# A change to a kernel

A Trainium2 kernel in raw Bass. Each change is traced through the code before it is run; then its result is given, and at the end why.

## The inputs

From the reference program:

~~~python
kernel_name = 'mk_flamingo_gated_d4_seqx_r8_41e615'
~~~

The reference program's inputs, by name, type and shape:

~~~text
x: float32 [4, 256, 256]
ctx_1024: float32 [4, 256, 128]
fside_BxSx2_0: float32 [4, 256, 2]
fside_BxS2xS2_0: float32 [4, 256, 256]
g_xattn: float32 [4]
g_ffn: float32 [4]
L0_xattn_in_proj_w: float32 [256, 128]
L0_xattn_conv_w: float32 [256, 4]
L0_xattn_conv_b: float32 [256]
L0_xattn_x_proj_w: float32 [40, 256]
L0_xattn_dt_proj_w: float32 [256, 8]
L0_xattn_dt_proj_b: float32 [256]
L0_xattn_A_log: float32 [256, 16]
L0_xattn_D: float32 [256]
L0_ffn_A: float32 [8, 64, 256]
L0_ffn_B: float32 [8, 256, 64]
L0_ffn_Wr: float32 [8, 256]
L0_ffn_br: float32 [8]
L1_xattn_Wq: float32 [256, 2048]
L1_xattn_Wk: float32 [128, 2048]
L1_xattn_Wv: float32 [128, 2048]
L1_xattn_Wo: float32 [2048, 256]
L1_xattn_gq: float32 [128]
L1_xattn_gk: float32 [128]
L1_ffn_w_gate: float32 [1024, 256]
L1_ffn_w_up: float32 [1024, 256]
L1_ffn_w_down: float32 [256, 1024]
L2_xattn_Wq: float32 [256, 256]
L2_xattn_Wkv: float32 [128, 512]
L2_xattn_Wout: float32 [256, 256]
L2_xattn_bout: float32 [256]
L2_ffn_gate_w: float32 [8, 256]
L2_ffn_w_up: float32 [8, 1024, 256]
L2_ffn_w_down: float32 [8, 256, 512]
L3_ffn_gate_w: float32 [256, 768]
L3_ffn_up_w: float32 [256, 768]
L3_ffn_down_w: float32 [768, 256]
L3_ffn_gate_scale: float32 [768]
L3_ffn_up_scale: float32 [768]
L3_ffn_down_scale: float32 [256]
~~~

## The kernel

This version passes the check below. Parts that the changes do not touch are left out, as marked.

~~~python
from contextlib import ExitStack
import numpy as np
import concourse.bass as bass
from concourse import mybir
ALU = mybir.AluOpType
ACT = mybir.ActivationFunctionType
AX = mybir.AxisListType
F32 = mybir.dt.float32
BF16 = mybir.dt.bfloat16
F16 = mybir.dt.float16
P = 128
NB, SEQ, DM = 4, 256, 256
NT = NB * SEQ // P
NTOK = NB * SEQ
DC = DM // P
CTX = 128
HALF = 512
# ... lines 18 to 29 left out
class Core:
    def __init__(self, nc, ctx, dram):
        self.nc, self.dram = nc, dram
        sb = lambda name, shape, dt=F32: ctx.enter_context(nc.sbuf_tensor(name, shape, dt))
        self.X = sb("X", [P, NT, DM])
        self.xn = sb("xn", [P, NT, DM])
        self.xnT = sb("xnT", [P, DC, NTOK])
        self.stats = sb("stats", [P, NT, 6])
        self.meanvar = sb("meanvar", [P, NT, 2])
        self.rstd = sb("rstd", [P, NT])
# ... lines 40 to 44 left out
        self.bank = ctx.enter_context(nc.psum_tensor("bank", [P, 8, HALF], F32))
        self.past = []
        self.xn_rows, self.x_rows = (nc.dram_tensor(n, [NTOK + P, DM], F32).ap() for n in ("moe_xn_rows", "moe_x_rows"))
        self.dump_zero = nc.alloc_semaphore(name="dump_zero")
        self.blank = sb("blank", [P, DM])
    def hold_ternary(self, ctx):
        sb = lambda name, shape, dt=F32: ctx.enter_context(self.nc.sbuf_tensor(name, shape, dt))
# ... lines 52 to 54 left out
        sb = lambda name, shape, dt=F32: ctx.enter_context(self.nc.sbuf_tensor(name, shape, dt))
# ... lines 56 to 65 left out
        sb = lambda name, shape, dt=F32: ctx.enter_context(self.nc.sbuf_tensor(name, shape, dt))
        self.wup, self.wdn = sb("wup", [P, 8, DC * 2 * HALF]), sb("wdn", [P, 8, HALF // P * DM])
    def hold_rounded(self, ctx):
        sb = lambda name, shape, dt=F32: ctx.enter_context(self.nc.sbuf_tensor(name, shape, dt))
# ... lines 70 to 77 left out
class Stage:
    def __init__(self, core, name):
        self.core, self.nc, self.name = core, core.nc, name
# ... lines 81 to 95 left out
    def sb(self, name, shape, dt=F32):
        return self.stack.enter_context(self.nc.sbuf_tensor(f"{self.name}_{name}", shape, dt))
# ... lines 98 to 100 left out
    def look_ahead(self):
        self.ahead_stats, self.ahead_aggr, self.ahead_root = (self.sem(n) for n in ("ahead_stats", "ahead_aggr", "ahead_root"))
    def ahead_stats_of(self, dve, tiles):
        c = self.core
        for t in tiles:
            dve.bn_stats(c.stats[:, t, :], c.X[:, t, :]).then_inc(self.ahead_stats, 1)
    def ahead_aggr_of(self, dve, tiles):
        c = self.core
        for t in tiles:
            dve.wait_ge(self.ahead_stats, t + 1)
            dve.bn_aggr(c.meanvar[:, t, :], c.stats[:, t, :]).then_inc(self.ahead_aggr, 1)
    def ahead_roots(self, act):
        c = self.core
        for h in range(2):
            cols = slice(h * NT // 2, (h + 1) * NT // 2)
            act.wait_ge(self.ahead_aggr, (h + 1) * NT // 2)
            act.activation(c.rstd[:, cols], c.meanvar[:, cols, 1], ACT.Sqrt, bias=c.eps[:, 0:1]).then_inc(self.ahead_root, 1)
    def ahead_reciprocal(self, dve, h):
        cols = slice(h * NT // 2, (h + 1) * NT // 2)
        dve.wait_ge(self.ahead_root, h + 1)
        dve.reciprocal(self.core.rstd[:, cols], self.core.rstd[:, cols])
    def normalise_vector(self, dve):
        c = self.core
        for t in range(NT):
            dve.tensor_scalar(c.xn[:, t, :], c.X[:, t, :], c.meanvar[:, t, 0:1], c.rstd[:, t:t + 1],
                              ALU.subtract, ALU.mult).then_inc(self.xn_ready, 1)
    def norm_vector(self, dve, complete=None):
# ... lines 128 to 137 left out
        for h, tiles in enumerate(halves):
# ... lines 139 to 142 left out
            for t in tiles:
                dve.tensor_scalar(c.xn[:, t, :], c.X[:, t, :], c.meanvar[:, t, 0:1], c.rstd[:, t:t + 1],
                                  ALU.subtract, ALU.mult).then_inc(self.xn_ready, 1)
# ... lines 146 to 153 left out
    def norm_root_half(self, act, h):
# ... lines 155 to 157 left out
        act.activation(c.rstd[:, cols], c.meanvar[:, cols, 1], ACT.Sqrt, bias=c.eps[:, 0:1]).then_inc(self.root_done, 1)
# ... lines 159 to 161 left out
    def norm_bring(self, act):
        c = self.core
        for h in range(2):
            act.wait_ge(self.turned, 4 * (h + 1))
            for k in range(DC):
                act.copy(c.xnT[:, k, h * HALF:(h + 1) * HALF], c.bank[:, 2 * k + h, :]).then_inc(self.xnT_ready, 1)
    def norm_scalar(self, act):
        self.norm_root(act)
        self.norm_bring(act)
# ... lines 171 to 179 left out
def stage_ssm(core):
    nc, d = core.nc, core.dram
    NS, TAPS, DR = 16, 4, 8
    CC = 2
    XR = 2 * NS + DR
# ... lines 185 to 193 stand in the diff
        starts = np.cumsum((0,) + widths).tolist()
        conv_w, conv_b, dt_b, skip, a_log, w_x = (chan[:, :, a:a + w] for a, w in zip(starts, widths))
        raw_gates = s.sb("raw_gates", [P, 8])
        a_neg = s.sb("a_neg", [P, CC, NS])
        w_dt2, w_xT = s.sb("w_dt2", [DR, CC * P]), s.sb("w_xT", [DR, CC * P])
# ... lines 199 to 205 stand in the diff
        b_row = s.sb("b_row", [P, NROW, NTOK])
        drive = s.sb("drive", [P, NDRIVE, NTOK])
# ... lines 208 to 224 stand in the diff
        gate = core.gates[:, 0:1]
# ... lines 226 to 238 stand in the diff
            @block.sync
            def _(sp):
                sp.dma_start(w_in[:, :], d["l0x_in"]).then_inc(S["in_s"], 16)
# ... lines 242 to 250 left out
                for rows in (core.xn_rows, core.x_rows):
                    sp.dma_start(rows[NTOK:NTOK + P, :], core.blank[:, :]).then_inc(core.dump_zero, 16)
                sp.wait_ge(S["rows_ready"], 1)
                sp.dma_start(b_spill, x_rows[0:NS, :]).then_inc(S["b_spilled"], 16)
# ... lines 255 to 268 stand in the diff
                                         ctxT[:, h * HALF:(h + 1) * HALF], start=True, stop=True)
                    last.then_inc(S["in_done"], 1)
                def steps_in(o, k):
                    for h in range(2):
                        last = pe.matmul(bank[:, DT_BANK[o] + h, :], w_c[:, k, o * P:(o + 1) * P],
                                         u[:, k, h * HALF:(h + 1) * HALF], start=k == 0, stop=k == CC - 1,
                                         skip_group_check=True)
                    if k == CC - 1:
                        last.then_inc(S["dt_done"], 1)
                pe.wait_ge(S["blank_set"], 1)
                keep_busy(5)
                pe.wait_ge(S["in_s"], 2 * 16)
                for k in range(CC):
# ... lines 282 to 299 left out
                for h in range(2):
                    for k in range(CC):
                        last = pe.matmul(bank[0:2 * NS, 2 + h, :], w_x[:, k, 0:2 * NS], u[:, k, h * HALF:(h + 1) * HALF],
                                         start=k == 0, stop=k == CC - 1, skip_group_check=True)
                last.then_inc(S["rows_done"], 1)
                pe.wait_ge(S["diag_ready"], CC)
                def skip_term(r):
                    for t in (2 * r, 2 * r + 1):
                        for k in range(CC):
                            at = t % 2 * DM + k * P
                            pe.matmul(bank[:, 4 + r, at:at + P], u[:, k, t * P:(t + 1) * P], skip_diag[:, k, :],
                                      start=t % 2 == 0 and k == 0, stop=False, skip_group_check=True)
                skip_term(0)
                skip_term(1)
                pe.wait_ge(S["rows_ready"], 1)
                for t in range(NT):
# ... lines 316 to 337 stand in the diff
                    last.then_inc(S["turned_round"], 1)
# ... lines 339 to 350 stand in the diff
                    act.wait_ge(S["in_done"], k + 1)
                    act.activation(two(conv[:, k, :]), bank[:, 2 * k:2 * k + 2, :], ACT.Identity,
                                   scale=conv_w[:, k, TAPS - 1:TAPS]).then_inc(S["tapped"], 1)
                def input_of(k):
                    act.wait_ge(S["conv_done"], k + 1)
                    act.activation(u[:, k, :], conv[:, k, :], ACT.Silu, bias=conv_b[:, k, :]).then_inc(S["u_ready"], 1)
                act.preload_act_table_set("silu_and_others")
                act.wait_ge(S["w_s"], 2 * 16)
                for k in range(CC):
                    tap(k)
                act.wait_ge(S["x_turned"], 1)
                act.copy(w_xT[:, :], bank[0:DR, 4, 0:CC * P]).then_inc(S["w_xT_ready"], 1)
                act.wait_ge(S["chained"], 1)
                act.copy(w_c[:, :, :], bank[:, 5, :].rearrange("p (k n) -> p k n", k=CC)).then_inc(S["w_c_ready"], 1)
                input_of(0)
# ... lines 366 to 403 stand in the diff
                    if n == 0:
                        act.wait_ge(S["delta_ready"], k + 1)
                    if i >= 2:
                        act.wait_ge(S["scanned"], i - 1)
                    act.activation(batches(bank[:, h, :])[:, :, 1:SEQ], batches(delta[:, k, h * HALF:(h + 1) * HALF])[:, :, 1:SEQ],
                                   ACT.Exp, scale=a_neg[:, k, n:n + 1]).then_inc(S["decay_ready"], 1)
                def weigh(n, r):
                    act.wait_ge(S["turned_round"], place[n, r] + 1)
                    await_count(act, S["gathered"], 4 * n + r - NSEEN + 1)
                    if (n, r) == (0, 0):
                        act.wait_ge(S["c_ready"], 1)
                    for j in range(2):
                        last = act.activation(seen[:, (4 * n + r) % NSEEN, j * DM:(j + 1) * DM],
# ... lines 417 to 443 stand in the diff
                pool.wait_ge(S["w_s"], 2 * 16)
                pool.wait_ge(S["ident_s"], 16)
# ... lines 446 to 474 stand in the diff
                def chain(ins):
                    steps[0] += 1
                    ins.then_inc(S["step"], 1)
# ... lines 478 to 484 stand in the diff
                    raw = bank[:, 2 * k:2 * k + 2, :].rearrange("p h (b n) -> p (h b) n", b=2)
                    for back in range(1, TAPS):
                        j = TAPS - 1 - back
                        late = out[:, :, back:SEQ]
                        ins = dve.scalar_tensor_tensor(late, raw[:, :, 0:SEQ - back], conv_w[:, k, j:j + 1], late, ALU.mult, ALU.add)
# ... lines 490 to 494 left out
                    dve.bn_stats(core.stats[:, t, :], core.X[:, t, :]).then_inc(s.stats_done, 1)
                for t in range(NT):
                    dve.wait_ge(s.stats_done, t + 1)
# ... lines 498 to 530 stand in the diff
                    dve.tensor_tensor_scan(state[:, n % 2, k, half], bank[:, h, :], drive[:, m % NDRIVE, half], 0.0,
                                           ALU.mult, ALU.add).then_inc(S["scanned"], 1)
                def weigh(n, r):
                    dve.wait_ge(S["turned_round"], place[n, r] + 1)
                    await_count(dve, S["gathered"], 4 * n + r - NSEEN + 1)
                    if n == 0:
                        dve.wait_ge(S["c_ready"], 1)
                    dve.tensor_tensor(two(seen[:, (4 * n + r) % NSEEN, :]), two(bank[:, ring((n, r)), :]),
                                      c_cols[:, n, 2 * r:2 * r + 2].unsqueeze(2).to_broadcast([P, 2, DM]), ALU.mult
                                      ).then_inc(S["dve_emptied"], 1)
                for n in range(NS):
                    for i in range(4 * n, 4 * n + 4):
# ... lines 543 to 556 stand in the diff
    chain(dve.tensor_tensor(rank, rank, rank8, ALU.mult))
    chain(dve.tensor_reduce(top, rank, AX.X, ALU.max))
    chain(dve.tensor_tensor(hot, rank, wide(top), ALU.is_equal))
def stage_lora_moe(core):
    nc, d = core.nc, core.dram
    NE, RANK = 8, 64
    ER = NE * RANK
    JC = ER // P
    with core.stage("lora") as s:
        wA, wB, wR = s.sb("wA", [P, DC, ER]), s.sb("wB", [P, JC, DM]), s.sb("wR", [P, DC, 32])
        bias, rank8 = s.sb("bias", [P, NE]), s.sb("rank8", [P, NE])
        lg, e8, rank, hot = (s.sb(n, [P, NT, NE]) for n in ("lg", "e8", "rank", "hot"))
        m1, emax, top, total, coef = (s.sb(n, [P, NT]) for n in ("m1", "emax", "top", "total", "coef"))
# ... lines 570 to 572 left out
        NW = DC * BIT_FF
        raw = [s.sb("raw0", [P, NW]), s.sb("raw1", [P, NW]), core.raw_in]
# ... lines 575 to 579 left out
        sums, sums_out = s.sem("sums"), s.sem("sums_out")
        loaded, padded, l_summed, l_brought, logits, shifted, exps, chained = (s.sem(n) for n in (
            "loaded", "padded", "l_summed", "l_brought", "logits", "shifted", "exps", "chained"))
        core.vo_in = s.sem("vo_in")
# ... lines 584 to 588 left out
        bank = core.bank
        lgp = bank[:, 4, 0:2 * P].rearrange("p (h j r) -> p j h r", h=2, j=4)[:, :, :, 0:NE]
        gate = core.gates[:, 4:5]
        with nc.Block() as block:
# ... lines 593 to 612 left out
            def _(pe):
# ... lines 614 to 628 left out
                def turn(t):
                    pe.wait_ge(masked, t + 1)
                    if t >= 2:
                        pe.wait_ge(hT_ready, t - 1)
                    for j in range(JC):
                        last = pe.transpose(bank[:, 2 + t % 2, j * P:(j + 1) * P], hm[:, t % 2, j * P:(j + 1) * P],
                                            core.ident[:, :])
                    last.then_inc(h_turned, 1)
# ... lines 637 to 649 left out
                for t in range(NT):
# ... lines 651 to 658 left out
                    if t == 3:
                        pe.wait_ge(sums, 3)
# ... lines 661 to 663 left out
            def _(act):
                junk = core.wvo[:, :, :].rearrange("p h n -> p (h n)")
                wk_flat, ctxT_flat = core.wk_half[:, 0, :, :].rearrange("p h n -> p (h n)"), core.ctxT_half[:, 0, :]
                def weigh(src, kind, k):
                    cols = slice(k * NTOK, (k + 1) * NTOK)
                    act.wait_ge(sizes_clear, 1)
                    await_count(act, weighed, (0, 2, 3)[kind] + k)
                    act.activation(junk[:, cols], src[:, cols], ACT.Square, scale=2.0 ** -20,
                                   accum_out=sizes[:, 4 * kind + k:4 * kind + k + 1]).then_inc(weighed, 1)
# ... lines 673 to 679 stand in the diff
                act.activation(e8[:, :, :], lg[:, :, :], ACT.Exp).then_inc(exps, 1)
                for t in range(NT):
                    act.wait_ge(h_turned, t + 1)
                    if t >= 2:
                        act.wait_ge(out_done, t - 1)
                    act.copy(hmT[:, t % 2, :, :], bank[:, 2 + t % 2, :]).then_inc(hT_ready, 1)
                    if t == 1:
                        act.wait_ge(half_in[0], 16)
                        weigh(core.wk_in, 0, 0)
                    if t == 2:
                        weigh(core.wk_in, 0, 1)
# ... lines 691 to 700 left out
                    if t == 6:
                        act.wait_ge(sized, 1)
                        act.activation(core.half_power[:, :], size[:, :], ACT.Sqrt, scale=2.0 ** 40).then_inc(rooted, 1)
# ... lines 704 to 714 left out
            def _(dve):
                links = [0]
                def chain(ins):
# ... lines 718 to 724 stand in the diff
                dve.wait_ge(logits, 1)
                chain(dve.tensor_tensor(lg[:, :, :].rearrange("p (j h) e -> p j h e", h=2), lgp,
                                        bias[:, :].unsqueeze(1).unsqueeze(1).to_broadcast([P, NT // 2, 2, NE]), ALU.add))
                chain(dve.tensor_reduce(m1[:, :], lg[:, :, :], AX.X, ALU.max))
                dve.tensor_tensor(lg[:, :, :], lg[:, :, :], wide(m1[:, :]), ALU.subtract).then_inc(shifted, 1)
# ... lines 730 to 732 left out
                one_hot_max(dve, s, chain, e8[:, :, :], emax[:, :], mid(rank8[:, :]), rank[:, :, :], top[:, :], hot[:, :, :])
# ... lines 734 to 740 left out
                def half_scales():
                    power, scale = core.half_power[:, :], core.half_scale[:, :]
# ... lines 743 to 746 left out
                    dve.tensor_scalar(scale, scale, HALF_TOP, None, ALU.mult).then_inc(half_ready, 1)
# ... lines 748 to 785 left out
def stage_attention_16(core):
    nc, d = core.nc, core.dram
    NH, HD = 16, 128
# ... lines 789 to 792 left out
    with core.stage("a16") as s:
# ... lines 794 to 809 left out
        bias = s.sb("bias", [P, 2, 2])
# ... lines 811 to 821 left out
        S = {n: s.sem(n) for n in names}
        bank = core.bank
        gate = core.gates[:, 1:2]
# ... lines 825 to 835 left out
        with nc.Block() as block:
# ... lines 837 to 850 left out
            def _(pe):
# ... lines 852 to 956 left out
                def turn(n, j):
                    i = 2 * n + j
                    pe.wait_ge(S["p_ready"], i + 1)
                    await_count(pe, S["pT_ready"], i)
                    for kc in range(2):
                        for q in range(2):
                            last = pe.transpose(bank[:, 4, kc * SEQ + q * P:kc * SEQ + (q + 1) * P],
                                                prob[:, j, q, kc * P:(kc + 1) * P], core.ident[:, :])
                    last.then_inc(S["p_turned"], 1)
# ... lines 966 to 975 left out
                def out(n, m, j):
# ... lines 977 to 982 left out
                    for q in range(2):
                        for a, b in THREE:
                            last = pe.matmul(bank[:, j, q * DM:(q + 1) * DM], mix_half[:, a, j, q * P:(q + 1) * P],
                                             vo_half[b][:, bass.ds(n - NH * m, 1), :].rearrange("p h n -> p (h n)"),
                                             start=first and q == 0 and (a, b) == THREE[0], stop=final and (a, b) == THREE[-1],
                                             skip_group_check=True)
                    last.then_inc(S["out_done"], 1)
                def keep_busy(n):
                    for _ in range(n):
                        pe.matmul(bank[:, 0, :], wk[:, 0, 0, :], ctxT[:, 0, 0:HALF], start=True, stop=True)
# ... lines 993 to 1043 left out
            def _(act):
# ... lines 1045 to 1115 left out
                def exps(n, p, j):
# ... lines 1117 to 1121 left out
                    for q in range(2):
                        last = act.activation(prob[:, j, q, :], bank[:, 2 + j, q * SEQ:(q + 1) * SEQ], ACT.Exp,
                                              scale=q_factor[:, p, 2 * j + q:2 * j + q + 1],
                                              bias=bias[:, j, q:q + 1], accum_out=total[:, j, q:q + 1])
# ... lines 1126 to 1213 left out
            def _(dve):
# ... lines 1215 to 1293 left out
                def top(n, j):
                    i = 2 * n + j
                    dve.wait_ge(S["s_done"], i + 1)
                    await_count(dve, S["exp_done"], i - 1)
                    dve.tensor_reduce(bias[:, j, :], bank[:, 2 + j, :].rearrange("p (q n) -> p q n", q=2), AX.X, ALU.max,
                                      negate=True).then_inc(S["top"], 1)
# ... lines 1300 to 1386 left out
def stage_bitnet(core):
# ... lines 1388 to 1392 left out
    NW = DC * FF
    with core.stage("bit") as s:
# ... lines 1395 to 1411 left out
        consts, step = s.sem("consts"), s.sem("step")
# ... lines 1413 to 1420 left out
        bank = core.bank
        gate = core.gates[:, 5:6]
        half_bf = lambda b: bank[:, b, :].bitcast(BF16)
        XQ_BANK = (5, 7)
        with nc.Block() as block:
# ... lines 1426 to 1430 left out
            def _(pe):
# ... lines 1432 to 1448 left out
                def turn(n):
                    pe.wait_ge(inter_ready, n + 1)
                    if n >= 1:
                        pe.wait_ge(interT_ready, n)
                    for j in range(4):
                        last = pe.transpose(bank[:, 2, j * P:(j + 1) * P], inter[:, n % 2, j * P:(j + 1) * P],
                                            core.ident[:, :])
                    last.then_inc(inter_turned, 1)
# ... lines 1457 to 1568 left out
            def _(dve):
                steps = [0]
                def chain(ins):
                    steps[0] += 1
                    ins.then_inc(step, 1)
                    dve.wait_ge(step, steps[0])
# ... lines 1575 to 1611 left out
                def butterflies(t):
                    dve.wait_ge(h_done, 2 * t + 2)
                    f0, f1 = fly[:, 0, :], fly[:, 1, :]
                    pair = lambda a, m: a.rearrange("p (a two b) -> p a two b", two=2, b=m * P)
# ... lines 1616 to 1642 left out
def stage_attention_32(core):
    nc, d = core.nc, core.dram
    NH, HD = 32, 8
# ... lines 1646 to 1654 left out
    SHIFT_ONE = 2.0 ** 13
    VW = HD + 1
    QUAD = 4
# ... lines 1658 to 1692 left out
        S = {n: s.sem(n) for n in names}
        placed = [s.sem(f"placed{k}") for k in range(NSH)]
        bank = core.bank
        half = lambda j: bank[:, j, :].bitcast(F16)
        gate = core.gates[:, 2:3]
# ... lines 1698 to 1740 left out
                def turn(t):
                    pe.wait_ge(S["lo_ready"], t + 1)
                    pe.wait_ge(S["hi_ready"], t + 1)
                    if t >= 2:
                        pe.wait_ge(S["q_stacked"], t - 1)
                        pe.wait_ge(S["k_stacked"], t - 1)
                    for k in range(2):
                        for u in range(NQ):
                            last = pe.transpose(half(4 + 2 * (t % 2) + k)[:, u * P:(u + 1) * P],
                                                slots[:, t % 2, k, QUAD * u:QUAD * (u + 1), :].rearrange("p h n -> p (h n)"),
                                                ident16[:, :])
                    last.then_inc(S["turned32"], 1)
                def keep_busy(n, into):
                    for _ in range(n):
                        pe.matmul(bank[:, into, :], k_stack[:, 0, 0:P], k_stack[:, 0, 0:HALF], start=True, stop=True)
# ... lines 1756 to 2000 left out
                def chain(ins):
                    steps[0] += 1
                    ins.then_inc(S["step"], 1)
                    dve.wait_ge(S["step"], steps[0])
# ... lines 2005 to 2030 left out
                dve.tensor_scalar(w_scale[:, :], w_scale[:, :], TOP, None, ALU.mult).then_inc(S["step"], 1)
                dve.tensor_scalar(power[:, :], power[:, :], 1.0 / TOP, None, ALU.mult).then_inc(S["step"], 1)
# ... lines 2033 to 2119 left out
def stage_moe(core):
    nc, d = core.nc, core.dram
    NE, FF = 8, 512
    JC = FF // P
# ... lines 2124 to 2132 left out
        lg, e8, rest, rank, hot, hot2, place = (s.sb(n, [P, NT, NE]) for n in (
            "lg", "e8", "rest", "rank", "hot", "hot2", "place"))
        m1, emax, esec, top, total = (s.sb(n, [P, NT]) for n in ("m1", "emax", "esec", "top", "total"))
        share = s.sb("share", [P, 2, NT])
        chosen = s.sb("chosen", [P, NT, NE], BF16)
        before, ones_h = s.sb("before", [P, P], BF16), s.sb("ones_h", [P, P], BF16)
# ... lines 2139 to 2165 left out
        xn_rows, x_rows = core.xn_rows, core.x_rows
# ... lines 2167 to 2172 left out
        core.x_back = [s.sem(f"x_back{h}") for h in range(2)]
        x_in = [s.sem(f"x_in{k}") for k in range(XBUF)]
        x_turned, xT_ready, up_done, silu_done, mixed, a_turned, aT_ready, down_done, y_ready = (s.sem(n) for n in (
            "x_turned", "xT_ready", "up_done", "silu_done", "mixed", "a_turned", "aT_ready", "down_done", "y_ready"))
        bank = core.bank
# ... lines 2178 to 2181 left out
        gate = core.gates[:, 6:7]
# ... lines 2183 to 2289 left out
                def keep_busy(n):
                    for _ in range(n):
                        pe.matmul(bank[:, 4, :], core.ident[:, :], core.xnT[:, 0, 0:HALF], start=True, stop=True)
# ... lines 2293 to 2404 left out
                def chain(ins):
                    links[0] += 1
                    ins.then_inc(chained, 1)
                    dve.wait_ge(chained, links[0])
# ... lines 2409 to 2520 left out
def stage_smooth_quant(core):
# ... lines 2522 to 2524 left out
    with core.stage("sq") as s:
# ... lines 2526 to 2548 left out
        w_in, c_in, step, shift_ready = s.sem("w_in"), s.sem("c_in"), s.sem("step"), s.sem("shift_ready")
        both = lambda n: [s.sem(f"{n}{r}") for r in range(2)]
        ratio, root, diag_s, row_s, diag_w, row_w, rowcopy_w = (both(n) for n in (
            "ratio", "root", "diag_s", "row_s", "diag_w", "row_w", "rowcopy_w"))
# ... lines 2553 to 2555 left out
        silu_done, a_ready, a_turned, times, added = (s.sem(n) for n in (
            "silu_done", "a_ready", "a_turned", "times", "added"))
        bank = core.bank
        gate = core.gates[:, 3:4]
# ... lines 2560 to 2566 left out
        with nc.Block() as block:
# ... lines 2568 to 2573 left out
            def _(pe):
                def keep_busy(n):
                    for _ in range(n):
                        pe.matmul(bank[:, 7, 0:2 * P], core.ones[:, :], core.ones[:, :].unsqueeze(1).to_broadcast([P, 2, P]),
                                  start=True, stop=True)
# ... lines 2579 to 2603 left out
                def quantised(r):
                    C = CHUNKS[r]
# ... lines 2606 to 2675 left out
            def _(dve):
                steps = [0]
                def chain(ins):
                    steps[0] += 1
                    ins.then_inc(step, 1)
                    dve.wait_ge(step, steps[0])
# ... lines 2682 to 2694 left out
                def quantised(r):
                    C = CHUNKS[r]
# ... lines 2697 to 2763 left out
def stage_fp8_ffn(core):
    nc, d = core.nc, core.dram
    FF = 768
    JC = FF // P
# ... lines 2768 to 2778 left out
        bank = core.bank
        split = lambda i, a: a[:, :].rearrange("p (c f) -> p c f", c=(DC, DC, JC)[i])
        w3 = [split(i, w) for i, w in enumerate(core.rounded_w)]
        gate = core.gates[:, 7:8]
# ... lines 2783 to 2879 left out
        core = Core(nc, ctx, dram)
# ... lines 2881 to 2970 left out
~~~

## The check

Each version is built for the chip and then run in the instruction-level simulator with its race detector on. The run must end, and the outputs must be finite and agree with the reference within bounds. A version can fail by a data race, a semaphore race, a deadlock, NaN or inf, wrong values, a read of memory that it has not written, or a refusal by the build. The simulator fills memory that was never written with NaN and refuses most reads of bytes that still belong to an earlier tile.

## Change 1, to the kernel above

~~~diff
--- before.py
+++ after.py
@@ -185,9 +185,11 @@
     NROW, NDRIVE, NSEEN = 4, 4, 4
     STEPS = CC * NS
     ROUNDS = NT // 2
-    Z_STEP = 8
+    BY_POOL = 5
+    LOG16 = 2.7725887
     LOG1P = (-0.22763299, 0.33254349, -0.49999199, 1.0)
     with core.stage("ssm") as s:
+        s.look_ahead()
         w_in, ctxT = s.sb("w_in", [P, CC * P]), s.sb("ctxT", [P, NTOK])
         widths = (TAPS, 1, 1, 1, NS, XR)
         chan = s.sb("chan", [P, CC, sum(widths)])
@@ -199,7 +201,7 @@
         w_c = s.sb("w_c", [P, CC, CC * P])
         skip_diag = s.sb("skip_diag", [P, CC, P])
         c_cols = s.sb("c_cols", [P, NS, NT])
-        sixteenth, log_var = s.sb("sixteenth", [P, 1]), s.sb("log_var", [P, NT])
+        mask_bias, log_var = s.sb("mask_bias", [P, CC, 1]), s.sb("log_var", [P, NT])
         conv = s.sb("conv", [P, CC, NTOK])
         u, delta, du, positive = (s.sb(n, [P, CC, NTOK]) for n in ("u", "delta", "du", "positive"))
         x_rows = s.sb("x_rows", [2 * NS, NTOK])
@@ -208,17 +210,17 @@
         state = s.sb("state", [P, 2, CC, NTOK])
         seen = s.sb("seen", [P, NSEEN, HALF])
         small, is_small = s.sb("small", [P, CC, NTOK]), s.sb("is_small", [P, CC, NTOK])
-        series = conv
+        series, sums = conv, conv
         z_turned = s.sb("z_turned", [P, NT // 2, HALF])
         gated = s.sb("gated", [P, NT // 2, HALF])
         b_spill = nc.dram_tensor("ssm_b_spill", [NS, NTOK], F32).ap()
         names = ("in_s", "w_s", "ident_s", "x_s", "gates_s", "set_up", "blank_set",
                  "in_done", "tapped", "conv_done", "u_ready", "x_turned", "w_xT_ready", "chained", "w_c_ready",
                  "rows_done", "rows_ready", "c_turned", "c_ready",
-                 "dt_done", "abs_done", "e_ready", "positive_ready", "small_known", "delta_ready", "soft", "a_exp",
-                 "a_ready", "step", "banks_zero", "diag_ready", "b_spilled", "logged", "root", "z_normal",
-                 "du_ready", "first_drive", "decay_ready", "drive_ready", "scanned", "turned_round", "act_emptied",
-                 "dve_emptied", "gathered", "gates_ready", "silu_z_done", "y_ready")
+                 "dt_done", "abs_done", "e_ready", "positive_ready", "small_known", "topped", "delta_ready", "soft", "a_exp",
+                 "a_ready", "step", "banks_zero", "diag_ready", "limits_ready", "b_spilled", "logged", "root", "z_normal",
+                 "first_du", "second_du", "decay_ready", "drive_ready", "scanned", "turned_round", "act_emptied",
+                 "dve_emptied", "gathered", "gates_ready", "silu_z_done", "sum_ready", "y_direct", "y_ready", "x_added", "x_closed")
         S = {n: s.sem(n) for n in names}
         b_in = [s.sem(f"b_in{r}") for r in range(NROW)]
         bank = core.bank
@@ -226,13 +228,13 @@
         DT_BANK = (0, 6)
         two = lambda a: a.rearrange("p (h n) -> p h n", h=2)
         batches = lambda a: a.rearrange("p (b n) -> p b n", n=SEQ)
-        rounds = []
-        for n in range(NS):
-            rounds += [(n, r) for r in range(ROUNDS)] + [(n, "z")] * (Z_STEP <= n < Z_STEP + ROUNDS)
+        LAST = NS - 1
+        rounds = [("z", r) for r in range(ROUNDS)] + [(n, r) for n in range(NS) for r in range(ROUNDS)]
         place = {q: i for i, q in enumerate(rounds)}
-        by_vector = lambda q: q[1] == 3 or q == (NS - 1, 2)
-        emptied = {q: sum(by_vector(o) == by_vector(q) for o in rounds[:place[q] + 1]) for q in rounds}
-        ring = lambda q: 2 + place[q] % 2
+        direct = ((LAST, 0), (LAST, 1))
+        by_vector = lambda q: q[0] != "z" and q[1] == 3
+        emptied = {q: sum(by_vector(o) == by_vector(q) for o in rounds[:place[q] + 1]) for q in rounds if q not in direct}
+        ring = lambda q: {(LAST, 2): 0, (LAST, 3): 1}.get(q, 3 - place[q] % 2)
         def await_emptied(engine, q):
             engine.wait_ge(S["dve_emptied" if by_vector(q) else "act_emptied"], emptied[q])
         with nc.Block() as block:
@@ -255,14 +257,13 @@
                 sp.wait_ge(S["b_spilled"], 16)
                 for n in range(NS):
                     if n >= NROW:
-                        sp.wait_ge(S["first_drive"], 1)
-                        sp.wait_ge(S["drive_ready"], CC * (n - NROW + 1) - 1)
+                        sp.wait_ge(S["drive_ready"], CC * (n - NROW + 1))
                     sp.dma_start(b_row[:, n % NROW, :], b_spill[n, :].partition_broadcast(P)).then_inc(b_in[n % NROW], 16)
             @block.tensor
             def _(pe):
-                def keep_busy(n):
+                def keep_busy(n, at=7):
                     for _ in range(n):
-                        pe.matmul(bank[:, 7, 0:DM], core.blank[:, 0:P], core.blank[:, :], start=True, stop=True)
+                        pe.matmul(bank[:, at, 0:DM], core.blank[:, 0:P], core.blank[:, :], start=True, stop=True)
                 def in_proj(k):
                     for h in range(2):
                         last = pe.matmul(bank[:, 2 * k + h, :], w_in[:, k * P:(k + 1) * P],
@@ -316,22 +317,18 @@
                     last = pe.transpose(bank[:, 2, t * 2 * NS:(t + 1) * 2 * NS], x_rows[:, t * P:(t + 1) * P],
                                         core.ident[0:2 * NS, 0:2 * NS])
                 last.then_inc(S["c_turned"], 1)
-                pe.wait_ge(S["positive_ready"], CC)
-                skip_term(2)
-                skip_term(3)
-                pe.wait_ge(S["c_ready"], 1)
                 def turn(q):
                     n, r = q
-                    if place[q] >= 2:
+                    if place[q] >= 2 and ring(q) >= 2:
                         await_emptied(pe, rounds[place[q] - 2])
-                    if r == "z":
+                    if n == "z":
                         pe.wait_ge(S["z_normal"], NT)
                     else:
                         pe.wait_ge(S["scanned"], 4 * n + 3 + r // 2)
                     for j in range(2):
                         for k in range(CC):
-                            if r == "z":
-                                src = core.xn[:, 2 * (n - Z_STEP) + k, j * P:(j + 1) * P]
+                            if n == "z":
+                                src = core.xn[:, 2 * r + k, j * P:(j + 1) * P]
                             else:
                                 src = state[:, n % 2, k, (2 * r + j) * P:(2 * r + j + 1) * P]
                             last = pe.transpose(bank[:, ring(q), j * DM + k * P:j * DM + (k + 1) * P], src, core.ident[:, :])
@@ -339,12 +336,25 @@
                 def gather(n, r):
                     await_emptied(pe, (n, r))
                     pe.matmul(bank[:, 4 + r, :], core.ident[:, :], seen[:, (4 * n + r) % NSEEN, :],
-                              start=False, stop=n == NS - 1, skip_group_check=True).then_inc(S["gathered"], 1)
-                for q, before in zip(rounds, [None] + rounds[:-1]):
+                              start=False, stop=n >= LAST - 1, skip_group_check=True).then_inc(S["gathered"], 1)
+                turn(("z", 0))
+                pe.wait_ge(S["positive_ready"], CC)
+                pe.wait_ge(S["small_known"], CC)
+                skip_term(2)
+                skip_term(3)
+                pe.wait_ge(S["c_ready"], 1)
+                for r in range(1, ROUNDS):
+                    turn(("z", r))
+                await_emptied(pe, ("z", 2))
+                keep_busy(8, ring((0, 0)))
+                for q, previous in zip(rounds[ROUNDS:-2], [None] + rounds[ROUNDS:-3]):
                     turn(q)
-                    if before is not None and before[1] != "z":
-                        gather(*before)
-                gather(*rounds[-1])
+                    if previous is not None and previous not in direct:
+                        gather(*previous)
+                turn((LAST, 2))
+                turn((LAST, 3))
+                gather(LAST, 2)
+                gather(LAST, 3)
             @block.scalar
             def _(act):
                 def tap(k):
@@ -366,38 +376,30 @@
                 input_of(1)
                 act.preload_act_table_set("natural_log_exp_and_others")
                 act.activation(a_neg[:, :, :], a_log[:, :, :], ACT.Exp).then_inc(S["a_exp"], 1)
-                def exponential(k):
-                    act.wait_ge(S["dt_done"], k + 1)
-                    act.activation(two(delta[:, k, :]), bank[:, DT_BANK[k]:DT_BANK[k] + 2, :], ACT.Abs, bias=dt_b[:, k, :]
-                                   ).then_inc(S["abs_done"], 1)
-                    act.wait_ge(S["abs_done"], k + 1)
-                    act.activation(small[:, k, :], delta[:, k, :], ACT.Exp, scale=-1.0).then_inc(S["e_ready"], 1)
-                def logarithm(k):
-                    act.wait_ge(S["e_ready"], k + 1)
-                    act.activation(delta[:, k, :], small[:, k, :], ACT.Ln, bias=1.0).then_inc(S["soft"], 1)
-                    act.activation(is_small[:, k, :], small[:, k, :], ACT.Relu, scale=-1.0, bias=sixteenth[:, 0:1]
-                                   ).then_inc(S["small_known"], 1)
-                def positive_part(k):
-                    act.activation(two(positive[:, k, :]), bank[:, DT_BANK[k]:DT_BANK[k] + 2, :], ACT.Relu,
-                                   bias=dt_b[:, k, :]).then_inc(S["positive_ready"], 1)
-                act.wait_ge(S["set_up"], 3)
-                for k in range(CC):
-                    exponential(k)
-                logarithm(0)
-                act.wait_ge(S["rows_done"], 1)
-                act.copy(two(x_rows[:, :]), bank[0:2 * NS, 2:4, :]).then_inc(S["rows_ready"], 1)
-                positive_part(0)
-                logarithm(1)
-                positive_part(1)
+                act.wait_ge(S["set_up"], 2)
                 act.wait_ge(s.aggr_done, NT)
                 act.activation(log_var[:, :], core.meanvar[:, :, 1], ACT.Ln, bias=core.eps[:, 0:1]).then_inc(S["logged"], 1)
                 act.wait_ge(S["logged"], 1)
                 act.activation(core.rstd[:, :], log_var[:, :], ACT.Exp, scale=-0.5).then_inc(S["root"], 1)
+                def soft_parts(k):
+                    raw = bank[:, DT_BANK[k]:DT_BANK[k] + 2, :]
+                    act.wait_ge(S["dt_done"], k + 1)
+                    act.activation(two(delta[:, k, :]), raw, ACT.Abs, bias=dt_b[:, k, :]).then_inc(S["abs_done"], 1)
+                    act.wait_ge(S["abs_done"], k + 1)
+                    act.activation(small[:, k, :], delta[:, k, :], ACT.Exp, scale=-1.0).then_inc(S["e_ready"], 1)
+                    act.wait_ge(S["e_ready"], k + 1)
+                    act.activation(delta[:, k, :], small[:, k, :], ACT.Ln, bias=1.0).then_inc(S["soft"], 1)
+                    act.activation(two(positive[:, k, :]), raw, ACT.Relu, bias=dt_b[:, k, :]).then_inc(S["positive_ready"], 1)
+                    act.wait_ge(S["limits_ready"], 1)
+                    act.activation(two(is_small[:, k, :]), raw, ACT.Relu, scale=-1.0, bias=mask_bias[:, k, :]
+                                   ).then_inc(S["small_known"], 1)
+                soft_parts(0)
+                act.wait_ge(S["rows_done"], 1)
+                act.copy(two(x_rows[:, :]), bank[0:2 * NS, 2:4, :]).then_inc(S["rows_ready"], 1)
+                soft_parts(1)
                 act.wait_ge(S["c_turned"], 1)
                 act.copy(c_cols[:, :, :], bank[:, 2, 0:NT * 2 * NS].rearrange("p (t n) -> p n t", t=NT)[:, NS:2 * NS, :]
                          ).then_inc(S["c_ready"], 1)
-                act.wait_ge(S["a_ready"], 1)
-                act.wait_ge(S["banks_zero"], 1)
                 def decay(i):
                     m, h = i // 2, i % 2
                     n, k = m // CC, m % CC
@@ -417,27 +419,31 @@
                                               bank[:, ring((n, r)), j * DM:(j + 1) * DM], ACT.Copy,
                                               scale=c_cols[:, n, 2 * r + j:2 * r + j + 1])
                     last.then_inc(S["act_emptied"], 1)
-                def bring_z(n):
-                    act.wait_ge(S["turned_round"], place[n, "z"] + 1)
-                    act.copy(z_turned[:, n - Z_STEP, :], bank[:, ring((n, "z")), :]).then_inc(S["act_emptied"], 1)
                 decay(0)
+                decay(1)
+                for r in range(ROUNDS):
+                    act.wait_ge(S["turned_round"], place["z", r] + 1)
+                    act.copy(z_turned[:, r, :], bank[:, ring(("z", r)), :]).then_inc(S["act_emptied"], 1)
                 for n in range(NS):
                     for r in range(3):
-                        decay(4 * n + r + 1)
+                        if 4 * n + r >= 1:
+                            decay(4 * n + r + 1)
                         if n >= 1:
                             weigh(n - 1, r)
-                    if n + 1 < NS:
+                    if n < LAST:
                         decay(4 * n + 4)
-                    if n >= 1 and (n - 1, "z") in place:
-                        bring_z(n - 1)
                 for r in range(2):
-                    weigh(NS - 1, r)
+                    act.wait_ge(S["gathered"], ROUNDS * (LAST - 1) + r + 1)
+                    act.copy(sums[:, r, 0:HALF], bank[:, 4 + r, :]).then_inc(S["sum_ready"], 1)
+                weigh(LAST, 2)
                 act.preload_act_table_set("silu_and_others")
                 act.wait_ge(S["gates_s"], 3 * 16)
                 act.activation(core.gates[:, :], raw_gates[:, :], ACT.Tanh).then_inc(S["gates_ready"], 1)
-                act.wait_ge(S["act_emptied"], emptied[NS - 1, 1])
                 for r in range(ROUNDS):
+                    act.wait_ge(S["act_emptied"], emptied["z", r])
                     act.activation(z_turned[:, r, :], z_turned[:, r, :], ACT.Silu).then_inc(S["silu_z_done"], 1)
+                act.preload_act_table_set("sqrt_and_others")
+                s.ahead_roots(act)
             @block.gpsimd
             def _(pool):
                 pool.memset(core.blank[:, :], 0.0).then_inc(S["blank_set"], 1)
@@ -446,29 +452,35 @@
                 for k in range(CC):
                     pool.tensor_scalar(skip_diag[:, k, :], core.ident[:, :], skip[:, k, :], None, ALU.mult
                                        ).then_inc(S["diag_ready"], 1)
-                pool.wait_ge(S["du_ready"], 1)
+                pool.tensor_scalar(mask_bias[:, :, :], dt_b, -1.0, -LOG16, ALU.mult, ALU.add).then_inc(S["limits_ready"], 1)
+                pool.wait_ge(S["root"], 1)
+                for t in range(BY_POOL, NT):
+                    pool.tensor_scalar(core.xn[:, t, :], core.X[:, t, :], core.meanvar[:, t, 0:1], core.rstd[:, t:t + 1],
+                                       ALU.subtract, ALU.mult).then_inc(S["z_normal"], 1)
+                def top(k):
+                    pool.wait_ge(S["soft"], k + 1)
+                    pool.wait_ge(S["positive_ready"], k + 1)
+                    pool.tensor_tensor(delta[:, k, :], positive[:, k, :], delta[:, k, :], ALU.add).then_inc(S["topped"], 1)
+                top(0)
+                pool.wait_ge(S["delta_ready"], 1)
+                pool.tensor_tensor(du[:, 0, :], delta[:, 0, :], u[:, 0, :], ALU.mult).then_inc(S["first_du"], 1)
+                top(1)
                 def drives(m):
                     n, k = m // CC, m % CC
-                    if k == 0 or m == 1:
+                    if k == 0:
                         pool.wait_ge(b_in[n % NROW], 16 * (n // NROW + 1))
+                    if m < CC:
+                        pool.wait_ge(S[("first_du", "second_du")[m]], 1)
                     if m >= NDRIVE:
                         pool.wait_ge(S["scanned"], 2 * (m - NDRIVE) + 2)
                     pool.tensor_tensor(drive[:, m % NDRIVE, :], du[:, k, :], b_row[:, n % NROW, :], ALU.mult
                                        ).then_inc(S["drive_ready"], 1)
-                def normal(t):
-                    pool.wait_ge(S["root"], 1)
-                    pool.tensor_scalar(core.xn[:, t, :], core.X[:, t, :], core.meanvar[:, t, 0:1], core.rstd[:, t:t + 1],
-                                       ALU.subtract, ALU.mult).then_inc(S["z_normal"], 1)
-                for m in range(1, STEPS):
-                    if m == CC:
-                        pool.wait_ge(S["first_drive"], 1)
+                for m in range(STEPS):
                     drives(m)
-                    if CC * (Z_STEP - 5) <= m < CC * (Z_STEP - 5) + NT:
-                        normal(m - CC * (Z_STEP - 5))
-                for r in range(ROUNDS):
+                for r in range(2):
                     pool.wait_ge(S["y_ready"], r + 1)
                     pair = core.X[:, 2 * r:2 * r + 2, :].rearrange("p t n -> p (t n)")
-                    pool.tensor_tensor(pair, pair, gated[:, r, :], ALU.add)
+                    pool.tensor_tensor(pair, pair, gated[:, r, :], ALU.add).then_inc(S["x_added"], 1)
             @block.vector
             def _(dve):
                 steps = [0]
@@ -478,7 +490,6 @@
                     dve.wait_ge(S["step"], steps[0])
                 dve.memset(core.ones[:, :], 1.0).then_inc(S["set_up"], 1)
                 dve.memset(core.eps[:, :], LN_EPS).then_inc(S["set_up"], 1)
-                dve.memset(sixteenth[:, :], 1.0 / 16).then_inc(S["set_up"], 1)
                 for k in range(CC):
                     dve.wait_ge(S["tapped"], k + 1)
                     out = conv[:, k, :].rearrange("p (b n) -> p b n", b=NB)
@@ -498,33 +509,29 @@
                     dve.bn_aggr(core.meanvar[:, t, :], core.stats[:, t, :]).then_inc(s.aggr_done, 1)
                 dve.wait_ge(S["a_exp"], 1)
                 dve.tensor_scalar(a_neg[:, :, :], a_neg[:, :, :], -1.0, None, ALU.mult).then_inc(S["a_ready"], 1)
+                dve.wait_ge(S["root"], 1)
+                for t in range(BY_POOL):
+                    dve.tensor_scalar(core.xn[:, t, :], core.X[:, t, :], core.meanvar[:, t, 0:1], core.rstd[:, t:t + 1],
+                                      ALU.subtract, ALU.mult).then_inc(S["z_normal"], 1)
                 for k in range(CC):
                     dve.wait_ge(S["e_ready"], k + 1)
                     chain(dve.tensor_scalar(series[:, k, :], small[:, k, :], LOG1P[0], None, ALU.mult))
                     for c in LOG1P[1:]:
                         chain(dve.scalar_tensor_tensor(series[:, k, :], series[:, k, :], c, small[:, k, :], ALU.add, ALU.mult))
                     dve.wait_ge(S["small_known"], k + 1)
-                    dve.wait_ge(S["soft"], k + 1)
-                    chain(dve.copy_predicated(delta[:, k, :], is_small[:, k, :].bitcast(mybir.dt.uint32), series[:, k, :]))
-                    dve.wait_ge(S["positive_ready"], k + 1)
-                    dve.tensor_tensor(delta[:, k, :], positive[:, k, :], delta[:, k, :], ALU.add).then_inc(S["delta_ready"], 1)
+                    dve.wait_ge(S["topped"], k + 1)
+                    dve.copy_predicated(delta[:, k, :], is_small[:, k, :].bitcast(mybir.dt.uint32), series[:, k, :]
+                                        ).then_inc(S["delta_ready"], 1)
                     if k == 0:
                         dve.memset(bank[:, 0:2, 0:HALF].rearrange("p h (b n) -> p h b n", n=SEQ)[:, :, :, 0:1], 0.0
                                    ).then_inc(S["banks_zero"], 1)
-                dve.wait_ge(S["delta_ready"], 1)
-                chain(dve.tensor_tensor(du[:, 0, :], delta[:, 0, :], u[:, 0, :], ALU.mult))
-                dve.wait_ge(b_in[0], 16)
-                dve.tensor_tensor(drive[:, 0, :], du[:, 0, :], b_row[:, 0, :], ALU.mult).then_inc(S["first_drive"], 1)
                 dve.wait_ge(S["delta_ready"], CC)
-                dve.tensor_tensor(du[:, 1, :], delta[:, 1, :], u[:, 1, :], ALU.mult).then_inc(S["du_ready"], 1)
+                dve.tensor_tensor(du[:, 1, :], delta[:, 1, :], u[:, 1, :], ALU.mult).then_inc(S["second_du"], 1)
                 def scan(i):
                     m, h = i // 2, i % 2
                     n, k = m // CC, m % CC
                     half = slice(h * HALF, (h + 1) * HALF)
-                    if m == 0:
-                        dve.wait_ge(S["first_drive"], 1)
-                    else:
-                        dve.wait_ge(S["drive_ready"], m)
+                    dve.wait_ge(S["drive_ready"], m + 1)
                     if n >= 2:
                         dve.wait_ge(S["turned_round"], place[n - 2, 2 * h + 1] + 1)
                     dve.wait_ge(S["decay_ready"], i + 1)
@@ -543,14 +550,42 @@
                         scan(i)
                     if n >= 1:
                         weigh(n - 1, 3)
-                weigh(NS - 1, 2)
-                weigh(NS - 1, 3)
+                def last_state(r):
+                    dve.wait_ge(S["turned_round"], place[LAST, r] + 1)
+                    dve.wait_ge(S["sum_ready"], r + 1)
+                    for j in range(2):
+                        part = slice(j * DM, (j + 1) * DM)
+                        last = dve.scalar_tensor_tensor(gated[:, r, part], bank[:, ring((LAST, r)), part],
+                                                        c_cols[:, LAST, 2 * r + j:2 * r + j + 1], sums[:, r, part],
+                                                        ALU.mult, ALU.add)
+                    last.then_inc(S["y_direct"], 1)
+                def close(r):
+                    dve.wait_ge(S["silu_z_done"], r + 1)
+                    if r < 2:
+                        dve.wait_ge(S["y_direct"], r + 1)
+                        y = gated[:, r, :]
+                    else:
+                        dve.wait_ge(S["gathered"], ROUNDS * LAST + r - 1)
+                        y = bank[:, 4 + r, :]
+                    dve.scalar_tensor_tensor(gated[:, r, :], y, gate, z_turned[:, r, :], ALU.mult, ALU.mult
+                                             ).then_inc(S["y_ready"], 1)
+                for r in range(2):
+                    last_state(r)
+                weigh(LAST, 3)
                 dve.wait_ge(S["gates_ready"], 1)
                 for r in range(ROUNDS):
-                    dve.wait_ge(S["silu_z_done"], r + 1)
-                    dve.wait_ge(S["gathered"], 4 * (NS - 1) + r + 1)
-                    dve.scalar_tensor_tensor(gated[:, r, :], bank[:, 4 + r, :], gate, z_turned[:, r, :], ALU.mult, ALU.mult
-                                             ).then_inc(S["y_ready"], 1)
+                    close(r)
+                for r in range(2, ROUNDS):
+                    dve.wait_ge(S["y_ready"], r + 1)
+                    pair = core.X[:, 2 * r:2 * r + 2, :].rearrange("p t n -> p (t n)")
+                    dve.tensor_tensor(pair, pair, gated[:, r, :], ALU.add).then_inc(S["x_closed"], 1)
+                for r in range(ROUNDS):
+                    dve.wait_ge(S["x_added"], r + 1) if r < 2 else dve.wait_ge(S["x_closed"], r - 1)
+                    s.ahead_stats_of(dve, range(2 * r, 2 * r + 2))
+                    if r % 2:
+                        s.ahead_aggr_of(dve, range(2 * r - 2, 2 * r + 2))
+                for h in range(2):
+                    s.ahead_reciprocal(dve, h)
 def one_hot_max(dve, s, chain, e, m, rank8, rank, top, hot):
     wide = lambda a: a.unsqueeze(2).to_broadcast([P, NT, 8])
     chain(dve.tensor_tensor(rank, e, wide(m), ALU.is_equal))
@@ -673,7 +708,7 @@
                 def high(halves, src, kind, k):
                     cols = slice(k * NTOK, (k + 1) * NTOK)
                     act.activation(halves[:, cols], src[:, cols], ACT.Copy, scale=core.half_scale[:, kind:kind + 1])
-                s.norm_scalar(act)
+                s.norm_bring(act)
                 act.wait_ge(l_summed, 1)
                 act.copy(l_rows[:, :], bank[:, 7, 0:SEQ]).then_inc(l_brought, 1)
                 act.wait_ge(shifted, 1)
@@ -718,7 +753,7 @@
                     links[0] += 1
                     ins.then_inc(chained, 1)
                     dve.wait_ge(chained, links[0])
-                s.norm_vector(dve)
+                s.normalise_vector(dve)
                 wide = lambda a: a.unsqueeze(2).to_broadcast([P, NT, NE])
                 mid = lambda a: a.unsqueeze(1).to_broadcast([P, NT, NE])
                 dve.wait_ge(loaded, 5 * 16)
~~~

### Trace

1. Hunks in order.
 - Constants: `Z_STEP` goes; `BY_POOL = 5`, `LOG16`; `s.look_ahead()` makes three semaphores.
 - `sixteenth` becomes `mask_bias` [P,2,1]; `sums` aliases `conv`; semaphore names change.
 - `rounds` puts z first; `ring` gives (15,2)→bank 0, (15,3)→bank 1, else 3 - place%2.
 - SP: `b_row` reuse waits on `drive_ready`.
 - PE: `turn(("z",0))` early, skip terms 2 and 3 later, `keep_busy(8, ring((0,0)))`, new tail.
 - ACT: `soft_parts`, z copies, `sums` copies, `ahead_roots`.
 - Pool: `mask_bias`, xn tiles 5..7, `top`, du 0, all drives, X for r 0,1.
 - DVE: xn tiles 0..4, `copy_predicated` last, `last_state`, `close`, statistics ahead.
 - lora: `norm_bring` and `normalise_vector` replace the full norms.

2. Places: z,r = 0..3, (n,r) = 4+4n+r. Ring: z0→3, z1→2, z2→3, z3→2, (0,0) place 4→3, (0,1)→2. (15,0) place 64→3, (15,1)→2, (15,2)→0, (15,3)→1. Emptied: act counts z 1..4, then three per n; (n,r<3) = 4+3n+r+1, but (15,0),(15,1) are excluded as keys while the sum still counts them: `sum(by_vector(o) == by_vector(q) for o in rounds[:place+1])`. For (15,2): o includes (15,0),(15,1), so the sum is 4+45+3 = 52. Actual `act_emptied` increments: z 4, n=0..14 three each = 45, then `weigh(LAST, 2)` 1 = 50. `weigh(LAST,0)` and `(LAST,1)` are gone. So is a wait for 52 issued?

3. Test of that question. `gather(LAST, 2)` calls `await_emptied(pe, (n, r))`, which does `engine.wait_ge(S["act_emptied"], emptied[(15,2)])`. by_vector((15,2)): q[0] = 15, q[1] == 3 false, so it is an act key. `emptied` comprehension: `sum(... for o in rounds[:place[q]+1])` over all rounds; the trailing `if q not in direct` filters keys only, not o. Slice length is 67; by_vector entries among them are (0..14,3) = 15; non-vector is 67-15 = 52. The increments on `act_emptied` are those in `weigh` of ACT and in the z copies. ACT's calls: loop n=0..15, `if n >= 1: weigh(n-1, r)` for r 0..2 gives 45; z loop gives 4; `weigh(LAST, 2)` gives 1. Total 50. No other printed line increments `act_emptied`; the DVE uses `dve_emptied`, Pool none.

4. Recheck of the old code for the counting basis: z rounds 4, n 0..14 three each 45, (15,0),(15,1) 2, total 51, `emptied[15,1]` = 51, equal to the ACT's increments then. The old count agreed with every round being emptied; the new direct rounds are emptied by `last_state`, which increments `y_direct`. The wait for 52 has two increments missing.

5. Does the increment maybe come in bulk? Each `last.then_inc(S["act_emptied"], 1)` adds 1. The printed `weigh` is shown with context lines; z copy adds 1. So PE stops before the matmul of `gather(LAST, 2)`, with `act_emptied` at 50.

6. Consequence: `gathered` reaches how much? gathers for n 0..14 in all r: 60. `gather(LAST,2)` and `(LAST,3)` never run. DVE `close(2)` waits `gathered >= 4*15+2-1 = 61`. It never arrives. ACT `weigh(LAST,2)` waits gathered 4*15+2-4+1 = 59, fine. DVE `weigh(15,3)` waits 60, fine. DVE then halts in `close(2)`, and the stage does not end.

7. Is PE reaching that point at all? The loop `zip(rounds[ROUNDS:-2], [None] + rounds[ROUNDS:-3])`: first q=(0,0), previous None; last q=(15,1), previous (15,0), skipped as direct. (15,0) has previous (14,3): gathered. turn((0,0)): place 4, awaits rounds[2] = z2, act 3. turn((15,0)): rounds[62] = (14,2), emptied 4+45 = 49, supplied by ACT. turn((15,1)): rounds[63] = (14,3), dve 15. Ring 0/1 turns wait only on `scanned` 63 and 64, whose scans read the decay in banks 0 and 1.

8. Earlier obstacles. PE `turn(("z",0))` waits `z_normal` 8: DVE gives 5 and Pool 3 after `root`. ACT gets `root` after `aggr_done`; DVE needs `conv` parts first, which PE and ACT supplied earlier. ACT `soft_parts(0)` needs `dt_done` and `limits_ready`. PE issues z0 after `rows_ready` and the c transposes; `rows_ready` follows `soft_parts(0)`, and PE finishes `steps_in` before. z0 writes bank 3 while ACT copied banks 2 and 3 into `x_rows` before `rows_ready`. Banks 6 and 7 skip terms wait `positive_ready` and `small_known` 2. z1 writes bank 2 after `c_ready`. No cycle is seen here.

9. Other new reads. `keep_busy(8, 3)` writes bank 3 after z2 is emptied, before the transposes by the same engine in order; z2 emptied is act 3, so z0 too. The `decay(0)` writes banks 0 and 1: the ACT no longer waits `banks_zero` or `a_ready`. `delta_ready` at k=0 is waited; `banks_zero` is incremented after it on DVE, writing column 0 of each batch in banks 0 and 1. The decay writes columns 1:SEQ of bank 0 after `delta_ready` 1, while the DVE memset of the same bank follows `copy_predicated`. Can they overlap? ACT must first complete `soft_parts(1)` and wait `c_turned`, which needs PE; nothing printed orders the memset before decay(0) by semaphore. In old code the wait was explicit.

10. Following that: `c_turned` is signalled after `rows_ready`, needing nothing of DVE. But `soft_parts(1)` on ACT needs only `dt_done`, `limits_ready`. PE z0 needs DVE tile work only for xn, before. So decay(0) waits `delta_ready` 1, then starts; the memset starts right after the same instruction. Both touch bank 0 in one quadrant, a PSUM conflict on two engines. This would be met early, before the end-of-stage wait, if `delta_ready` is the last gate. The waits of ACT's `decay(0)` and `decay(1)` are `delta_ready` k+1 only. For the timing: DVE starts its chain for k=0 after `e_ready` 1, four ops of 1024 columns, then waits `topped`; ACT meanwhile runs some eight activations of 1024. A checker that goes by order would report it in either case.

11. Check for another ordering path: `a_ready` precedes the DVE chain in program order, so `delta_ready` covers it. `banks_zero` is incremented by the later memset, so nothing covers it. The bytes are disjoint (column 0 against 1:SEQ), but the bank is shared; the scan on DVE reads both, behind its own memset. The byte sets do not overlap, so a fault here needs the bank conflict itself to occur in time.

12. Weighing. The conflict in step 10 is possible: decay(0) becomes ready exactly when the memset does or later, and the disjoint columns leave only timing. The short PE-to-count mismatch is certain on every schedule: 52 awaited, 50 supplied, PE halts, DVE halts at `gathered` 61. The forecast is a hang at the end of the ssm stage, with the bank conflict as the main rival.

Verdict before the run: it deadlocks (chance of passing: 3 in 100).

### Result

The version failed with a data race.

~~~text
PsumBankConflict: PSUM bank conflict (core 0): Activation WRITE(bank) and the earlier DVE WRITE(bank) both use PSUM bank 0, partitions 0-31, and nothing orders them: the earlier instruction is DVE instruction #36 and engine Activation is only synchronized with DVE instructions through #35.
Prior Instruction I-1251 : DVE Memset out=[dt.float32@bank_set:[[4096, 128], [256, 4]]] mode=Const constant=0  update:S[ssm_banks_zero]++1
Current Instruction I-749 : ACT Activation wait:S[ssm_delta_ready]>=1 out=[dt.float32@bank_set+1:[[4096, 128], [256, 2], [1, 255]]] in=[dt.float32@ssm_delta_set+1:[[2048, 128], [256, 2], [1, 255]], 0, dt.float32@ssm_a_neg_set:[[32, 128], [1, 1]], 0] func=ActivationFunctionType.Exp  update:S[ssm_decay_ready]++1
~~~

## Trying a fix

Step 10 found it: ACT I-749, `decay(0)`, waits only `delta_ready`, covering DVE through #35; the bank 0 memset is #36. Restoring the `banks_zero` wait before both opening decays orders banks 0 and 1. Step 3's 52 against 50 is also real; `emptied` must omit `direct` rounds.

~~~diff
--- before.py
+++ after.py
@@ -234,5 +234,6 @@
         direct = ((LAST, 0), (LAST, 1))
         by_vector = lambda q: q[0] != "z" and q[1] == 3
-        emptied = {q: sum(by_vector(o) == by_vector(q) for o in rounds[:place[q] + 1]) for q in rounds if q not in direct}
+        emptied = {q: sum(by_vector(o) == by_vector(q) and o not in direct for o in rounds[:place[q] + 1])
+                   for q in rounds if q not in direct}
         ring = lambda q: {(LAST, 2): 0, (LAST, 3): 1}.get(q, 3 - place[q] % 2)
         def await_emptied(engine, q):
@@ -420,4 +421,5 @@
                                               scale=c_cols[:, n, 2 * r + j:2 * r + j + 1])
                     last.then_inc(S["act_emptied"], 1)
+                act.wait_ge(S["banks_zero"], 1)
                 decay(0)
                 decay(1)
~~~

The memset needs `delta_ready` 1, whose ACT inputs come from `soft_parts(0)`, already issued, so the restored wait closes no cycle. With direct rounds omitted, `gather(LAST, 2)` awaits 50, exactly the supply, and `gathered` reaches 62 for `close(3)`; earlier counts stay as they were. The remaining risk is a later fault that the early stop hid, in the look-ahead statistics, the lora norm or the rounding of the new mask. Chance of passing: 85 in 100.

The patched version passed the check.

The run confirms the patched version as a whole, which was not run on a chip. The restored wait cures the bank conflict with no more order than banks 0 and 1 need, and gives up only the unsafe overlap of the memset with the first decays. All of the change's restructuring stays. The corrected count agrees with the supply of 50, but no run tested that hunk alone, so the hang rests on arithmetic.

## Why change 1 failed

The rule is in the Trainium skill's page on PSUM: accesses of two engines must be ordered by bank and 32-partition quadrant, so disjoint columns do not help. Before the change, `act.wait_ge(S["banks_zero"], 1)` stood ahead of the first decay and supplied that order.

The second fault has its own rule: a wait count may include only rounds whose increments are still issued. Rounds moved to `last_state` signal `y_direct`, not `act_emptied`.

A chip could be harmed by the first fault too: the same page reports that overlapping accesses raise `PSUM_COLLISION` and that colliding ScalarE or VectorE writes are mostly dropped. Whether these two overlap in time was not run.

The trace in hindsight. Steps 9 and 10 found the real pair and the missing `banks_zero` order. Steps 11 and 12 then discounted it: "a fault here needs the bank conflict itself to occur in time". Step 10 had already said that a checker going by order "would report it in either case". The pair was unordered on every schedule, and `decay(0)` precedes all the gathers, so the report came before the hang could.

The count of steps 2 to 6 holds. It is a second fault that the first one hid, and no run showed it as a hang.

Step 7 erred slightly: both turns in banks 0 and 1 wait for `scanned` 64, since `4 * n + 3 + r // 2` gives 64 for r = 2 and r = 3. Step 10 also erred in saying that `c_turned` needs nothing of DVE: the transposes read `x_rows`, which comes from `u`, and ACT makes `u` only after `act.wait_ge(S["conv_done"], k + 1)`, which awaits DVE. That earlier DVE work still does not cover the memset. Step 9 erred in saying that `decay(0)` writes banks 0 and 1: it writes `bank[:, h, :]` with h = 0, so bank 0 only, and `decay(1)` writes bank 1.

To carry over. When a change deletes a wait on a PSUM initialisation, check that a remaining wait covers the initialising instruction itself and not merely the one before it, and judge the pair by bank and quadrant. When two faults are found, rank an unordered pair early in the program above a certain hang at its end.
